# A change to a kernel

A Trainium2 kernel in raw Bass. Each change is traced through the code before it is run; then its result is given, and at the end why.

## The kernel

This version passes the check below. Parts that the changes do not touch are left out, as marked.

~~~python
from contextlib import ExitStack
import concourse.bass as bass
from concourse import mybir
ALU = mybir.AluOpType
ACT = mybir.ActivationFunctionType
AX_X = mybir.AxisListType.X
F32 = mybir.dt.float32
BF16 = mybir.dt.bfloat16
I32 = mybir.dt.int32
P = 128
EPS = 1e-5
TOP_K = 2
def xattn_moe_kernel(nc, x, ctx_in, wq, bq, wo, bo, gate_wt, gate_b, w1, b1, w3, b3, w2, b2,
                     sw1, sb1, sw3, sb3, sw2, sb2, out):
    B, S, D = x.shape
    T = B * S
    NT = T // P
    TB = S // P
    DK = 16
    H = D // DK
    GH = 4
    NG = H // GH
    KC = D // P
    E, _, F = w1.shape
# ... lines 25 to 30 stand in the diff
    ctx_v = ctx_in.rearrange("b (j p) d -> b p j d", p=P)
# ... lines 32 to 39 stand in the diff
        def sem(name):
            return stack.enter_context(nc.semaphore(name))
        xres = sb("xres", [P, NT, D])
        xn = sb("xn", [P, NT, D])
        wq_sb = sb("wq_sb", [P, KC, D])
# ... lines 45 to 47 left out
        ident = sb("ident", [P, P])
# ... lines 49 to 63 left out
        sw13_sb = sb("sw13_sb", [P, KC, 2 * F])
        sw2_sb = sb("sw2_sb", [P, FC, D])
        sb13_sb = sb("sb13_sb", [P, FC, 2])
        gw_sb = sb("gw_sb", [P, KC, E])
        gb_sb = sb("gb_sb", [P, E])
# ... lines 69 to 74 left out
        v_all = arena[:, o:o + V_N].rearrange("p (j g d h) -> p j g d h", j=NT, g=NG, h=GH)
# ... lines 76 to 80 left out
        w2_sb = arena[:, W13_N:W13_N + W2_N].rearrange("p (e c d) -> p e c d", e=E, c=FC)
# ... lines 82 to 91 stand in the diff
            for name, n in parts:
# ... lines 93 to 95 left out
        pb, fb, eb = carve(PB), carve(FB), carve(EB)
# ... lines 97 to 99 left out
        kf = pb["kf"].rearrange("p (k s) -> p k s", k=KC)
# ... lines 101 to 118 stand in the diff
        lex = sb("lex", [P, NT, E])
        sco = sb("sco", [P, NT, E])
        bia = sb("bia", [P, NT, E])
        cand = sb("cand", [P, NT, E])
        oneh = sb("oneh", [P, TOP_K, NT, E])
        rt1 = sb("rt1", [P, NT])
        rt2 = sb("rt2", [P, NT])
        rw = sb("rw", [P, TOP_K, NT])
        selb = sb("selb", [P, NT, E], BF16)
        tri = sb("tri", [P, P], BF16)
        ones_b = sb("ones_b", [P, P], BF16)
        cum = sb("cum", [P, NT + 1, E])
# ... lines 131 to 145 stand in the diff
        s_const = sem("s_const")
# ... lines 147 to 149 left out
        s_sw = sem("s_sw")
        s_zero = sem("s_zero")
        s_ew = sem("s_ew")
# ... lines 153 to 187 left out
        s_norm = sem("s_norm")
        s_gTp = sem("s_gTp")
        s_gT = sem("s_gT")
        s_gp = sem("s_gp")
        s_ge = sem("s_ge")
        s_glp = sem("s_glp")
        s_gl = sem("s_gl")
        s_lsh = sem("s_lsh")
# ... lines 196 to 202 stand in the diff
        s_z1 = sem("s_z1")
        s_h1 = sem("s_h1")
        s_dn1 = sem("s_dn1")
        s_y1 = sem("s_y1")
        s_xb = [sem(f"s_xb{r}") for r in range(2)]
        s_xbp = sem("s_xbp")
        s_xbe = sem("s_xbe")
        s_upa = sem("s_upa")
        s_up = sem("s_up")
        s_upc = sem("s_upc")
# ... lines 213 to 217 left out
        s_oe = sem("s_oe")
        s_os = [sem(f"s_os{r}") for r in range(2)]
        s_g = [sem(f"s_g{r}") for r in range(4)]
        s_fin = sem("s_fin")
        s_out = sem("s_out")
        def loop(eng, lo, hi, body):
            with eng.Fori(lo, hi) as i:
                body(i)
# ... lines 226 to 229 left out
        SR = 7 * DK
# ... lines 231 to 233 left out
        def ring_base(b):
            return PRE + PER + (PER + TB) * (b - 1) if not isinstance(b, int) or b else PRE
# ... lines 236 to 254 left out
        def bank_of(b, k):
            return (ring_base(b if isinstance(b, int) and b == 0 else 1) + k) % 3
        RING_END = ring_base(B - 1) + batch_units(B - 1)[1]
        block = stack.enter_context(nc.Block())
        @block.sync
        def _(sp):
# ... lines 261 to 280 left out
            sp.dma_start(sw13_sb[:, :, 0:F], sw1.rearrange("(k p) f -> p k f", p=P)).then_inc(s_sw, 16)
            sp.dma_start(sw13_sb[:, :, F:2 * F], sw3.rearrange("(k p) f -> p k f", p=P)).then_inc(s_sw, 16)
            sp.dma_start(sw2_sb[:, 0:FC - 1, :], sw2[0:(FC - 1) * P, :].rearrange("(c p) d -> p c d", p=P)).then_inc(s_sw, 16)
            sp.dma_start(sw2_sb[0:FL, FC - 1, :], sw2[(FC - 1) * P:F, :]).then_inc(s_sw, 16)
            sp.dma_start(sw2_sb[FL:FL + 1, FC - 1, :], sb2.rearrange("(a d) -> a d", a=1)).then_inc(s_sw, 16)
            for n, bias in enumerate((sb1, sb3)):
                sp.dma_start(sb13_sb[:, 0:FC - 1, n], bias[0:(FC - 1) * P].rearrange("(c p) -> p c", p=P)).then_inc(s_sw, 16)
# ... lines 288 to 295 stand in the diff
                    sp.dma_start(dram[b].rearrange("(n g) d (h s) -> (g d h) n s", g=NG // KC, s=S),
                                 parts.rearrange("p t k s -> p (t k) s")).then_inc(s, 16)
            def stacks(b, g):
                qd, kd = (dram[b].rearrange("(t g) d s -> g t d s", g=NG)[g] for dram in (q_dram, k_dram))
                for part in range(2):
                    rows = slice(3 * DK * part, 3 * DK * (part + 1))
                    sp.dma_start(q_st[rows, g, :, :].rearrange("p h s -> p (h s)"),
                                 qd[part:part + 1].to_broadcast([3, DK, GH * S])).then_inc(s_st[g], 16)
                    sp.dma_start(k_st[rows, g, :, :].rearrange("p h s -> p (h s)"), kd).then_inc(s_st[g], 16)
                rows = slice(6 * DK, 7 * DK)
# ... lines 306 to 341 left out
            for e in range(E):
                sp.dma_start(w13_sb[:, e, :, 0:F], w1[e].rearrange("(k p) f -> p k f", p=P)).then_inc(s_ew, 16)
                sp.dma_start(w13_sb[:, e, :, F:2 * F], w3[e].rearrange("(k p) f -> p k f", p=P)).then_inc(s_ew, 16)
                sp.dma_start(w2_sb[:, e, 0:FC - 1, :], w2[e, 0:(FC - 1) * P, :].rearrange("(c p) d -> p c d", p=P)).then_inc(s_ew, 16)
            sp.dma_start(w2_sb[0:FL, :, FC - 1, :], w2[:, (FC - 1) * P:F, :].rearrange("e p d -> p e d")).then_inc(s_ew, 16)
            sp.dma_start(w2_sb[FL:FL + 1, :, FC - 1, :], b2.rearrange("(a e) d -> a e d", a=1)).then_inc(s_ew, 16)
# ... lines 348 to 358 stand in the diff
            AHEAD = 4
            for n in range(AHEAD):
                rows_in(n, n % 2)
            def blocks(n, par, r):
                rows_in(n + AHEAD, par)
                results_out(n, par)
            NP = (MAX_BLOCKS - AHEAD) // 2 * 2
            pairs(sp, NP, blocks)
            for n in range(NP, MAX_BLOCKS):
                if n + AHEAD < MAX_BLOCKS:
# ... lines 369 to 375 left out
        def _(pool):
            chain = [0]
            def link(ins):
                chain[0] += 1
                ins.then_inc(s_pool, 1)
                pool.wait_ge(s_pool, chain[0])
# ... lines 382 to 390 left out
            pool.affine_select(out=tri[:, :], in_=tri[:, :], compare_op=ALU.is_gt, fill=0.0, base=0,
                               pattern=[[1, P]], channel_multiplier=-1).then_inc(s_const, 1)
            pool.memset(ones_b[:, :], 1.0).then_inc(s_const, 1)
            pool.iota(iota_e[:, :], [[1, E]], base=-E, channel_multiplier=0,
                      allow_small_or_imprecise_dtypes=True).then_inc(s_const, 1)
            pool.iota(iota_n[:, :], [[1, MAX_BLOCKS]], base=0, channel_multiplier=0,
# ... lines 397 to 402 stand in the diff
            def split(b):
# ... lines 404 to 421 left out
                                 v_all[:, TB * b:TB * b + TB, g, :, :].rearrange("p j d h -> p j h d")).then_inc(s_vg, 1)
# ... lines 423 to 435 stand in the diff
                if j >= 4:
                    pool.wait_ge(s_fin, j - 3)
# ... lines 438 to 444 stand in the diff
                         (s_xbe, 1), (s_h, 2), (s_hT, 1)):
                act.sem_inc(s, n)
            act.wait_ge(s_bq, 16)
            act.activation(bqs_sb[:, :], bq_sb[:, :], ACT.Copy, scale=SCALE).then_inc(s_act, 1)
            def rstd_guess(n):
                act.wait_ge(s_var, n + 1)
                act.activation(lnv[:, :], var[:, :], ACT.Ln).then_inc(s_act, 1)
                act.wait_ge(s_act, n + 2)
                act.activation(y0[:, :], lnv[:, :], ACT.Exp, scale=-0.5).then_inc(s_y0, 1)
# ... lines 454 to 487 left out
            def exps_and_guess(b):
                for g in range(NG):
                    exps(NG * b + g)
# ... lines 491 to 529 stand in the diff
                act.activation(xbT[:, par, :, :], ps[:, 0, 0:D].rearrange("p (k s) -> p k s", k=KC),
                               ACT.Copy).then_inc(s_xbe, 1)
            def h_make(n, par):
                act.wait_ge(s_z, n + 1)
                act.wait_ge(s_hp, n + 1)
                act.activation(e_h[:, par, :], e_z[:, par, :], ACT.Silu).then_inc(s_h, 1)
# ... lines 536 to 548 left out
            NP = (MAX_BLOCKS - 2) // 2 * 2
            pairs(act, NP, blocks)
            for n in range(NP, MAX_BLOCKS):
                h_evac(n, n % 2)
                if n + 2 < MAX_BLOCKS:
# ... lines 554 to 559 stand in the diff
                dve.sem_inc(s, n)
# ... lines 561 to 647 left out
            def outputs_back(i, g, c0):
                dve.wait_ge(s_dve, c0 + 2)
                dve.transpose(aT[:, g, :], tB[:, :, :].rearrange("p a b -> p (a b)")).then_inc(s_norm, 1)
# ... lines 651 to 654 left out
                outputs_back(i, g, c0)
# ... lines 656 to 662 stand in the diff
                    scores_tile(k, k % 3, u, n)
# ... lines 664 to 725 left out
            loop(dve, 1, B - 1, steps)
            steps(B - 1)
            normalise(NG * B - 1, NG - 1, A1 + 3 * (NG * B) - 4)
            for j in range(TB):
                x_one(RING_END + j, (bank_of(1, 0) + (RING_END - ring_base(1)) + j) % 3, TB * (B - 1) + j, j)
            A2 = A1 + 3 * NG * B - 4 + 2
# ... lines 732 to 819 stand in the diff
            def blocks(n, par):
                ex = dve.value_load(blk[0:1, bass.ds(n, 1)], min_val=0, max_val=E - 1)
                dve.wait_ge(s_upa, n + 1)
                if not isinstance(n, int) or n:
                    dve.wait_ge(s_z, n)
                dve.tensor_tensor(e_a[:, :], ps[:, 1 + 2 * par, 0:F], b13_sb[:, ex, 0:F], ALU.add).then_inc(s_dve, 1)
# ... lines 826 to 839 left out
            NP = (MAX_BLOCKS - 1) // 2 * 2
            pairs(dve, NP, pair)
            for n in range(NP, MAX_BLOCKS):
                if n + 1 < MAX_BLOCKS:
# ... lines 844 to 862 stand in the diff
                pe.wait_ge(s_v, 2 * b + 2)
                for c in range(KC):
                    for j in range(TB):
                        ins = pe.transpose(ps[:, 2 + c, P * j:P * j + P], cst[:, par, j, P * c:P * c + P], ident[:, :])
                    ins.then_inc(s_cTp, 1)
                pe.wait_ge(s_xn, b + 1)
                pe.wait_ge(s_xT, 2 * b + 2)
                for c in range(KC):
                    for j in range(TB):
                        ins = pe.transpose(ps[:, c, P * j:P * j + P], xn_tile(b, j, c), ident[:, :])
# ... lines 873 to 894 left out
            def xn_tile(b, j, c):
                return xn[:, TB * b + j, P * c:P * c + P]
# ... lines 897 to 911 left out
            def out_projection(n, bank, j):
                pe.wait_ge(s_rc, n + 1)
                for g in range(NG):
                    ins = pe.matmul(ps[:, BR + bank, 0:D], aT[:, g, P * j:P * j + P], wo_sb[:, g, :],
                                    start=(g == 0), stop=(g == NG - 1))
                ins.then_inc(s_rp, 1)
# ... lines 918 to 933 left out
            def steps(b):
                offs, total = batch_units(b)
                rb = ring_base(b)
                for g in range(NG):
# ... lines 938 to 962 left out
                    if g == 0 and with_wo:
                        pe.wait_ge(s_norm, NG * b)
                        for j in range(TB):
                            out_projection(rb + k, bank_of(b, k), j)
# ... lines 967 to 969 left out
            loop(pe, 1, B - 1, steps)
            steps(B - 1)
# ... lines 972 to 1020 stand in the diff
                    for c in range(FC):
                        rows = P if c < FC - 1 else FL + 1
# ... lines 1023 to 1036 stand in the diff
                pe.wait_ge(s_xb[par], 16 * r + 16)
                pe.wait_ge(s_xbe, n + 1)
                for k in range(KC):
                    ins = pe.transpose(ps[:, 0, P * k:P * k + P], xb[:, par, P * k:P * k + P], ident[:, :])
                ins.then_inc(s_xbp, 1)
            def up(n, par, half, ex):
                if half == 0:
                    pe.wait_ge(s_xbe, n + 2)
                    pe.wait_ge(s_upc, n + 1)
                for k in range(KC):
                    ins = pe.matmul(ps[:, 1 + 2 * par + half, 0:F], xbT[:, par, k, :],
                                    w13_sb[:, ex, k, F * half:F * half + F], start=(k == 0), stop=(k == KC - 1))
                ins.then_inc((s_upa, s_up)[half], 1)
# ... lines 1050 to 1064 left out
            def step(n, par, r):
                if not isinstance(n, int) or n + 1 < MAX_BLOCKS:
                    ex_next = expert_of(n + 1)
                    up(n + 1, 1 - par, 0, ex_next)
                h_transpose(n, par)
                if not isinstance(n, int) or n + 2 < MAX_BLOCKS:
                    x_transpose(n + 2, par, r + 1)
                if not isinstance(n, int) or n + 1 < MAX_BLOCKS:
                    up(n + 1, 1 - par, 1, ex_next)
                down(n, par, expert_of(n))
# ... lines 1075 to 1077 left out
            up(0, 0, 0, ex_first)
            up(0, 0, 1, ex_first)
            NP = (MAX_BLOCKS - 2) // 2 * 2
# ... lines 1081 to 1086 stand in the diff
def kernel(**inputs):
# ... lines 1088 to 1107 left out
~~~

## The check

Each version is built for the chip and then run in the instruction-level simulator with its race detector on. The run must end, and the outputs must be finite and agree with the reference within bounds. A version can fail by a data race, a semaphore race, a deadlock, NaN or inf, wrong values, a read of memory that it has not written, or a refusal by the build. The simulator fills memory that was never written with NaN and refuses most reads of bytes that still belong to an earlier tile.

## Change 1, to the kernel above

~~~diff
--- before.py
+++ after.py
@@ -25,6 +25,9 @@
     FC = -(-F // P)
     FL = F - (FC - 1) * P
     MAX_BLOCKS = (T * TOP_K + E * (P - 1)) // P
+    REG = T + P
+    SPARE = E * REG
+    SPARE_BLOCKS = MAX_BLOCKS - T * TOP_K // P
     assert S == 512 and D == 256 and H == 16 and FL % 32 == 0 and FL < P
     SCALE = float(DK) ** -0.5
     x_v = x.rearrange("b (j p) d -> b p j d", p=P)
@@ -32,8 +35,8 @@
     out_v = out.rearrange("b (j p) d -> (b j) p d", p=P)
     q_dram = nc.dram_tensor("q_parts", (B, 3 * NG, DK, GH * S), BF16).ap()
     k_dram = nc.dram_tensor("k_parts", (B, 3 * NG, DK, GH * S), BF16).ap()
-    xs_dram = nc.dram_tensor("slot_rows", (MAX_BLOCKS * P, D), F32).ap()
-    os_dram = nc.dram_tensor("slot_results", (MAX_BLOCKS * P, D), F32).ap()
+    xs_dram = nc.dram_tensor("slot_rows", (SPARE + SPARE_BLOCKS * P, D), F32).ap()
+    os_dram = nc.dram_tensor("block_results", (MAX_BLOCKS * P, D), F32).ap()
     with ExitStack() as stack:
         def sb(name, shape, dt=F32):
             return stack.enter_context(nc.sbuf_tensor(name, shape, dt))
@@ -82,10 +85,10 @@
         b13_sb = arena[:, W13_N + W2_N:W13_N + W2_N + B13_N].rearrange("p (e f) -> p e f", e=E)
         PB = [("cst", 2 * TB * D), ("xT", KC * S), ("cT", KC * S), ("kf", KC * S), ("qf", KC * S),
               ("qparts", 3 * KC * S // 2), ("kparts", 3 * KC * S // 2)]
-        FB = [("x2T", KC * T), ("lgT", S), ("sa", 2 * S), ("sz", 2 * S), ("shT", FC * S)]
-        EB = [("xb", 2 * D), ("xbT", 2 * D), ("ez", 2 * F), ("eh", 2 * F),
-              ("ehT", 2 * FC * P), ("eo", 2 * D)]
-        assert sum(n for _, n in EB) <= KC * T
+        FB = [("x2T", KC * T), ("lgT", S), ("sa", 2 * S), ("sz", 2 * S), ("shT", FC * S),
+              ("xb", 2 * D), ("eo", 2 * D)]
+        EB = [("xbT", 2 * D), ("ez", 2 * F), ("eh", 2 * F), ("ehT", 2 * FC * P)]
+        assert sum(n for _, n in EB) <= KC * (T - S)
         work = sb("work", [P, max(sum(n for _, n in PB), sum(n for _, n in FB))])
         def carve(parts):
             at, got = 0, {}
@@ -101,18 +104,18 @@
         qf = pb["qf"].rearrange("p (k s) -> p k s", k=KC)
         qparts = pb["qparts"].bitcast(BF16).rearrange("p (t k s) -> p t k s", t=3, k=KC)
         kparts = pb["kparts"].bitcast(BF16).rearrange("p (t k s) -> p t k s", t=3, k=KC)
-        x2T = fb["x2T"].rearrange("p (k t) -> p k t", k=KC)
+        x2T = fb["x2T"].rearrange("p (b k s) -> p b k s", b=B, k=KC)
         lgT = fb["lgT"]
         sh_a = fb["sa"].rearrange("p (r s) -> p r s", r=2)
         sh_z = fb["sz"].rearrange("p (r s) -> p r s", r=2)
         sh_hT = fb["shT"].rearrange("p (c s) -> p c s", c=FC)
-        xb = eb["xb"].rearrange("p (r d) -> p r d", r=2)
+        xb = fb["xb"].rearrange("p (r d) -> p r d", r=2)
         xbT = eb["xbT"].rearrange("p (r k s) -> p r k s", r=2, k=KC)
         e_a, e_c = fb["sa"][:, 0:F], fb["sa"][:, F:2 * F]
         e_z = eb["ez"].rearrange("p (r f) -> p r f", r=2)
         e_h = eb["eh"].rearrange("p (r f) -> p r f", r=2)
         e_hT = eb["ehT"].rearrange("p (r c s) -> p r c s", r=2, c=FC)
-        e_o = eb["eo"].rearrange("p (r d) -> p r d", r=2)
+        e_o = fb["eo"].rearrange("p (r d) -> p r d", r=2)
         gath = fb["x2T"][:, 0:4 * TOP_K * D].rearrange("p (r k d) -> p r k d", r=4, k=TOP_K)
         lg = sb("lg", [P, NT, E])
         lsh = sb("lsh", [P, NT, E])
@@ -131,15 +134,25 @@
         iota_e = sb("iota_e", [P, E])
         iota_n = sb("iota_n", [P, MAX_BLOCKS])
         iota_c = sb("iota_c", [P, NT])
+        iota_r = sb("iota_r", [P, E])
+        iota_p = sb("iota_p", [P, E])
+        cnt = sb("cnt", [P, 2, NT, E])
+        total = sb("total", [P, E])
+        skip = sb("skip", [P, E])
+        rowf = sb("rowf", [P, MAX_BLOCKS])
+        blkrow = sb("blkrow", [P, MAX_BLOCKS], I32)
+        fillf = sb("fillf", [P, E])
+        fill = sb("fill", [P, E], I32)
         cmpc = sb("cmpc", [P, E, NT])
         nblk = sb("nblk", [P, E])
         bend = sb("bend", [P, E + 1])
-        off = sb("off", [P, E])
         cmpn = sb("cmpn", [P, MAX_BLOCKS, E])
         blkf = sb("blkf", [P, MAX_BLOCKS])
         blk = sb("blk", [P, MAX_BLOCKS], I32)
         slotf = sb("slotf", [P, TOP_K, NT])
         slot = sb("slot", [P, TOP_K, NT], I32)
+        shift = sb("shift", [P, E])
+        place = sb("place", [P, TOP_K, NT], I32)
         zrow = sb("zrow", [P, D])
         ps = stack.enter_context(nc.psum_tensor("ps", [P, 8, 512], F32))
         stack.enter_context(nc.allow_non_contiguous_dma(reason="a few bias vectors, one value per partition"))
@@ -196,7 +209,11 @@
         s_lex = sem("s_lex")
         s_sel = sem("s_sel")
         s_cnt = sem("s_cnt")
-        s_route = sem("s_route")
+        s_cntc = sem("s_cntc")
+        s_slots = sem("s_slots")
+        s_fill = sem("s_fill")
+        s_blk = sem("s_blk")
+        s_place = sem("s_place")
         s_scat = sem("s_scat")
         s_up1 = sem("s_up1")
         s_a1 = sem("s_a1")
@@ -288,8 +305,8 @@
                 sp.dma_start(sb13_sb[0:FL, FC - 1, n:n + 1], bias[(FC - 1) * P:F].rearrange("(p a) -> p a", a=1)).then_inc(s_sw, 16)
             sp.dma_start(gw_sb[:, :, :], gate_wt.rearrange("(k p) e -> p k e", p=P)).then_inc(s_sw, 16)
             sp.dma_start(gb_sb[:, :], gate_b.rearrange("(a e) -> a e", a=1).to_broadcast([P, E])).then_inc(s_sw, 16)
-            sp.dma_start(xs_dram.rearrange("(n p) d -> p n d", p=P),
-                         zrow[:, :].rearrange("p (a d) -> p a d", a=1).to_broadcast([P, MAX_BLOCKS, D])).then_inc(s_zero, 16)
+            sp.dma_start(xs_dram[SPARE:SPARE + SPARE_BLOCKS * P, :].rearrange("(n p) d -> p n d", p=P),
+                         zrow[:, :].rearrange("p (a d) -> p a d", a=1).to_broadcast([P, SPARE_BLOCKS, D])).then_inc(s_zero, 16)
             def parts_out(b, par, r):
                 for ready, parts, dram, s in ((s_ks, kparts, k_dram, s_kd), (s_qs, qparts, q_dram, s_qd)):
                     sp.wait_ge(ready, b + 2)
@@ -348,11 +365,14 @@
             for n, bias in enumerate((b1, b3)):
                 sp.dma_start(b13_sb[:, :, n * F:n * F + F],
                              bias.rearrange("(a e) f -> a e f", a=1).to_broadcast([P, E, F])).then_inc(s_ew, 16)
-            sp.wait_ge(s_scat, 16 * TOP_K * NT)
-            sp.wait_ge(s_up1, FC * B)
+            sp.wait_ge(s_blk, 1)
+            sp.wait_ge(s_zero, 16)
+            sp.wait_ge(s_scat, 16 * (TOP_K * NT + E))
+            def first_slot(n):
+                return sp.value_load(blkrow[0:1, bass.ds(n, 1)], min_val=0, max_val=SPARE + (SPARE_BLOCKS - 1) * P)
             def rows_in(n, par):
                 sp.wait_ge(s_xbp, n + 1)
-                sp.dma_start(xb[:, par, :], xs_dram.rearrange("(n p) d -> n p d", p=P)[n]).then_inc(s_xb[par], 16)
+                sp.dma_start(xb[:, par, :], xs_dram[bass.ds(first_slot(n), P), :]).then_inc(s_xb[par], 16)
             def results_out(n, par):
                 sp.wait_ge(s_oe, n + 3)
                 sp.dma_start(os_dram.rearrange("(n p) d -> n p d", p=P)[n], e_o[:, par, :]).then_inc(s_os[par], 16)
@@ -397,6 +417,10 @@
                       allow_small_or_imprecise_dtypes=True).then_inc(s_const, 1)
             pool.iota(iota_c[:, :], [[P, NT]], base=0, channel_multiplier=0,
                       allow_small_or_imprecise_dtypes=True).then_inc(s_const, 1)
+            pool.iota(iota_r[:, :], [[REG, E]], base=0, channel_multiplier=0,
+                      allow_small_or_imprecise_dtypes=True).then_inc(s_const, 1)
+            pool.iota(iota_p[:, :], [[0, E]], base=0, channel_multiplier=1,
+                      allow_small_or_imprecise_dtypes=True).then_inc(s_const, 1)
             link(pool.memset(tB[:, :, :], 0.0))
             pool.memset(tB[:, :, DK:DK + 1], 1.0).then_inc(s_const, 1)
             pool.sem_inc(s_ks, 1)
@@ -423,13 +447,19 @@
             pool.wait_ge(s_v, 2 + 2 * B)
             for i in range(NG * B):
                 v_group(i // NG, i % NG)
-            pool.wait_ge(s_route, 1)
-            pool.wait_ge(s_zero, 16)
-            for j in range(NT):
-                for k in range(TOP_K):
-                    pool.indirect_dma_start(
-                        out=xs_dram, out_offset=bass.IndirectOffsetOnAxis(ap=slot[:, k, j:j + 1], axis=0),
-                        in_=xn[:, j, :], in_offset=None).then_inc(s_scat, 16)
+            for part, tiles in enumerate(((0, NT - TB), (NT - TB, NT))):
+                pool.wait_ge(s_slots, part + 1)
+                for j in range(*tiles):
+                    for k in range(TOP_K):
+                        pool.indirect_dma_start(
+                            out=xs_dram, out_offset=bass.IndirectOffsetOnAxis(ap=slot[:, k, j:j + 1], axis=0),
+                            in_=xn[:, j, :], in_offset=None).then_inc(s_scat, 16)
+            pool.wait_ge(s_fill, 1)
+            for e in range(E):
+                pool.indirect_dma_start(
+                    out=xs_dram, out_offset=bass.IndirectOffsetOnAxis(ap=fill[:, e:e + 1], axis=0),
+                    in_=zrow[:, :], in_offset=None).then_inc(s_scat, 16)
+            pool.wait_ge(s_place, 1)
             pool.wait_ge(s_os[0], 16 * ((MAX_BLOCKS + 1) // 2) + 16)
             pool.wait_ge(s_os[1], 16 * (MAX_BLOCKS // 2) + 16)
             for j in range(NT):
@@ -438,7 +468,7 @@
                 for k in range(TOP_K):
                     pool.indirect_dma_start(
                         out=gath[:, j % 4, k, :], out_offset=None, in_=os_dram,
-                        in_offset=bass.IndirectOffsetOnAxis(ap=slot[:, k, j:j + 1], axis=0)).then_inc(s_g[j % 4], 16)
+                        in_offset=bass.IndirectOffsetOnAxis(ap=place[:, k, j:j + 1], axis=0)).then_inc(s_g[j % 4], 16)
         @block.scalar
         def _(act):
             for s, n in ((s_cT, 2), (s_xT, 2), (s_kf, 2), (s_qf, 2), (s_exp, 2), (s_gT, 2), (s_ge, 1),
@@ -491,39 +521,48 @@
                     if g == 1:
                         rstd_guess(B - 1 + b)
             loop(act, 1, B, exps_and_guess)
-            def g_evac(b):
+            def x2T_evac(b, bank):
                 for c in range(KC):
                     act.wait_ge(s_gTp, 2 * b + c + 1)
-                    act.activation(x2T[:, c, bass.ds(S * b, S)], ps[:, 3 + c, :], ACT.Copy).then_inc(s_gT, 1)
+                    act.activation(x2T[:, b, c, :], ps[:, bank + c, :], ACT.Copy).then_inc(s_gT, 1)
+            def logits_evac(b, bank):
                 act.wait_ge(s_gp, b + 1)
                 act.wait_ge(s_glp, b + 1)
-                act.activation(lgT[0:E, :], ps[0:E, 5, :], ACT.Copy).then_inc(s_ge, 1)
-            g_evac(0)
-            rstd_guess(2 * B - 1)
-            loop(act, 1, B, g_evac)
-            act.wait_ge(s_lsh, 1)
-            act.activation(lex[:, :, :], lsh[:, :, :], ACT.Exp).then_inc(s_lex, 1)
-            def shared(b):
-                def first(c):
-                    n = FC * b + c
-                    rows = P if c < FC - 1 else FL
-                    act.wait_ge(s_up1, n + 1)
-                    act.activation(sh_a[0:rows, c % 2, :], ps[0:rows, 2 * (c % 2), :], ACT.Identity,
-                                   bias=sb13_sb[0:rows, c, 0:1]).then_inc(s_a1, 1)
-                def silu(c):
-                    n = FC * b + c
-                    rows = P if c < FC - 1 else FL
-                    act.wait_ge(s_z1, n + 1)
-                    if c == 0:
-                        act.wait_ge(s_dn1, 4 * b + 4)
-                    act.activation(sh_hT[0:rows, c, :], sh_z[0:rows, c % 2, :], ACT.Silu).then_inc(s_h1, 1)
-                first(0)
-                first(1)
-                silu(0)
-                first(2)
-                silu(1)
-                silu(2)
-            loop(act, 0, B, shared)
+                act.activation(lgT[0:E, :], ps[0:E, bank, :], ACT.Copy).then_inc(s_ge, 1)
+            def exp_logits(part, lo, hi):
+                act.wait_ge(s_lsh, part + 1)
+                act.activation(lex[:, lo:hi, :], lsh[:, lo:hi, :], ACT.Exp).then_inc(s_lex, 1)
+            def sh_first(b, c):
+                rows = P if c < FC - 1 else FL
+                act.wait_ge(s_up1, FC * b + c + 1)
+                act.activation(sh_a[0:rows, c % 2, :], ps[0:rows, 2 * (c % 2), :], ACT.Identity,
+                               bias=sb13_sb[0:rows, c, 0:1]).then_inc(s_a1, 1)
+            def sh_silu(b, c):
+                rows = P if c < FC - 1 else FL
+                act.wait_ge(s_z1, FC * b + c + 1)
+                if c == 0:
+                    act.wait_ge(s_dn1, 4 * b + 4)
+                act.activation(sh_hT[0:rows, c, :], sh_z[0:rows, c % 2, :], ACT.Silu).then_inc(s_h1, 1)
+            def shared(b, after_first=lambda: None):
+                sh_first(b, 0)
+                after_first()
+                sh_first(b, 1)
+                sh_silu(b, 0)
+                sh_first(b, 2)
+                sh_silu(b, 1)
+                sh_silu(b, 2)
+            for b in range(B - 1):
+                x2T_evac(b, 3)
+                logits_evac(b, 5)
+                if b == 0:
+                    rstd_guess(2 * B - 1)
+            exp_logits(0, 0, NT - TB)
+            shared(0)
+            x2T_evac(B - 1, 4)
+            logits_evac(B - 1, 4)
+            shared(1, lambda: exp_logits(1, NT - TB, NT))
+            for b in range(2, B - 1):
+                shared(b)
             def x_evac(n, par):
                 act.wait_ge(s_xbp, n + 3)
                 act.wait_ge(s_up, n + 1)
@@ -554,6 +593,7 @@
                     x_evac(n + 2, n % 2)
                 if n + 1 < MAX_BLOCKS:
                     h_make(n + 1, 1 - n % 2)
+            shared(B - 1)
         @block.vector
         def _(dve):
             for s, n in ((s_v, 2), (s_qs, 1), (s_rc, 3), (s_pvc, 1), (s_gl, 1), (s_y1, 1), (s_upc, 2), (s_oe, 2)):
@@ -656,7 +696,7 @@
             def x_one(n, bank, tile, k):
                 dve.wait_ge(s_rp, n + 1)
                 dve.tensor_tensor(xres[:, tile, :], ps[:, BR + bank, 0:D], xres[:, tile, :], ALU.add).then_inc(s_rc, 1)
-            dve.wait_ge(s_const, 11)
+            dve.wait_ge(s_const, 13)
             for n in range(2):
                 for u in range(GH * TB):
                     k = n * (GH * TB + 1) + u
@@ -732,88 +772,138 @@
             dve.wait_ge(s_rc, 3 + RING_END + TB)
             layer_norm(2 * B - 1, B - 1)
             c = [A2]
-            def logits(b):
+            def logits(b, bank):
                 dve.wait_ge(s_glp, b + 2)
-                dve.tensor_copy(lg[:, bass.ds(TB * b, TB), :],
-                                ps[:, 6, 0:TB * E].rearrange("p (j e) -> p j e", j=TB)).then_inc(s_gl, 1)
-            loop(dve, 0, B, logits)
-            dve.wait_ge(s_gl, 1 + B)
-            dve.wait_ge(s_sw, 16 * 11)
-            def shared(b):
-                for c in range(FC):
-                    n = FC * b + c
-                    rows = P if c < FC - 1 else FL
-                    dve.wait_ge(s_a1, n + 1)
-                    if not isinstance(b, int) or n >= 2:
-                        dve.wait_ge(s_h1, n - 1)
-                    dve.scalar_tensor_tensor(sh_z[0:rows, c % 2, :], ps[0:rows, 2 * (c % 2) + 1, :],
-                                             sb13_sb[0:rows, c, 1:2], sh_a[0:rows, c % 2, :],
-                                             ALU.add, ALU.mult).then_inc(s_z1, 1)
-                for j in range(TB):
-                    dve.wait_ge(s_dn1, 4 * b + j + 5)
-                    if j % 2 == 1:
-                        tile = TB * b + j - 1
-                        dve.tensor_tensor(xres[:, bass.ds(tile, 2), :],
-                                          ps[:, 6 + j // 2, :].rearrange("p (j d) -> p j d", j=2),
-                                          xres[:, bass.ds(tile, 2), :], ALU.add).then_inc(s_y1, 1)
+                dve.tensor_copy(lg[:, TB * b:TB * b + TB, :],
+                                ps[:, bank, 0:TB * E].rearrange("p (j e) -> p j e", j=TB)).then_inc(s_gl, 1)
+            def sh_product(b, c):
+                n = FC * b + c
+                rows = P if c < FC - 1 else FL
+                dve.wait_ge(s_a1, n + 1)
+                if n >= 2:
+                    dve.wait_ge(s_h1, n - 1)
+                dve.scalar_tensor_tensor(sh_z[0:rows, c % 2, :], ps[0:rows, 2 * (c % 2) + 1, :],
+                                         sb13_sb[0:rows, c, 1:2], sh_a[0:rows, c % 2, :],
+                                         ALU.add, ALU.mult).then_inc(s_z1, 1)
+            def sh_add(b, half):
+                tile = TB * b + 2 * half
+                dve.wait_ge(s_dn1, 4 * b + 2 * half + 6)
+                dve.tensor_tensor(xres[:, tile:tile + 2, :],
+                                  ps[:, 6 + half, :].rearrange("p (j d) -> p j d", j=2),
+                                  xres[:, tile:tile + 2, :], ALU.add).then_inc(s_y1, 1)
             def link(ins):
                 c[0] += 1
                 ins.then_inc(s_dve, 1)
                 dve.wait_ge(s_dve, c[0])
-            def over_e(v):
-                return v.rearrange("p (j a) -> p j a", a=1).to_broadcast([P, NT, E])
-            def over_j(v):
-                return v.rearrange("p (a e) -> p a e", a=1).to_broadcast([P, NT, E])
-            link(dve.reduce_max(rt1[:, :], lg[:, :, :], axis=AX_X))
-            dve.tensor_tensor(lsh[:, :, :], lg[:, :, :], over_e(rt1[:, :]), ALU.subtract).then_inc(s_lsh, 1)
-            dve.wait_ge(s_lex, 1)
-            link(dve.reduce_sum(rt1[:, :], lex[:, :, :], axis=AX_X))
-            link(dve.reciprocal(rt2[:, :], rt1[:, :]))
-            link(dve.tensor_tensor(sco[:, :, :], lex[:, :, :], over_e(rt2[:, :]), ALU.mult))
-            link(dve.tensor_tensor(bia[:, :, :], sco[:, :, :], over_j(gb_sb[:, :]), ALU.add))
-            for k in range(TOP_K):
-                link(dve.reduce_max(rt1[:, :], bia[:, :, :], axis=AX_X))
-                link(dve.tensor_tensor(cand[:, :, :], bia[:, :, :], over_e(rt1[:, :]), ALU.is_equal))
-                link(dve.tensor_tensor(cand[:, :, :], cand[:, :, :], over_j(iota_e[:, :]), ALU.mult))
-                link(dve.tensor_reduce(rt2[:, :], cand[:, :, :], AX_X, ALU.min))
-                link(dve.tensor_tensor(oneh[:, k, :, :], over_j(iota_e[:, :]), over_e(rt2[:, :]), ALU.is_equal))
-                link(dve.tensor_tensor(cand[:, :, :], sco[:, :, :], oneh[:, k, :, :], ALU.mult))
-                link(dve.reduce_sum(rw[:, k, :], cand[:, :, :], axis=AX_X))
-                if k + 1 < TOP_K:
-                    link(dve.scalar_tensor_tensor(bia[:, :, :], oneh[:, k, :, :], -3.0e38, bia[:, :, :],
-                                                  ALU.mult, ALU.add))
-            dve.tensor_tensor(selb[:, :, :], oneh[:, 0, :, :], oneh[:, 1, :, :], ALU.add).then_inc(s_sel, 1)
+            def over_e(v, n):
+                return v.rearrange("p (j a) -> p j a", a=1).to_broadcast([P, n, E])
+            def over_j(v, n):
+                return v.rearrange("p (a e) -> p a e", a=1).to_broadcast([P, n, E])
+            def choose(part, lo, hi):
+                n, js = hi - lo, slice(lo, hi)
+                link(dve.reduce_max(rt1[:, js], lg[:, js, :], axis=AX_X))
+                dve.tensor_tensor(lsh[:, js, :], lg[:, js, :], over_e(rt1[:, js], n), ALU.subtract).then_inc(s_lsh, 1)
+                dve.wait_ge(s_lex, part + 1)
+                link(dve.reduce_sum(rt1[:, js], lex[:, js, :], axis=AX_X))
+                link(dve.reciprocal(rt2[:, js], rt1[:, js]))
+                link(dve.tensor_tensor(sco[:, js, :], lex[:, js, :], over_e(rt2[:, js], n), ALU.mult))
+                link(dve.tensor_tensor(bia[:, js, :], sco[:, js, :], over_j(gb_sb[:, :], n), ALU.add))
+                for k in range(TOP_K):
+                    link(dve.reduce_max(rt1[:, js], bia[:, js, :], axis=AX_X))
+                    link(dve.tensor_tensor(cand[:, js, :], bia[:, js, :], over_e(rt1[:, js], n), ALU.is_equal))
+                    link(dve.tensor_tensor(cand[:, js, :], cand[:, js, :], over_j(iota_e[:, :], n), ALU.mult))
+                    link(dve.tensor_reduce(rt2[:, js], cand[:, js, :], AX_X, ALU.min))
+                    link(dve.tensor_tensor(oneh[:, k, js, :], over_j(iota_e[:, :], n), over_e(rt2[:, js], n), ALU.is_equal))
+                    if k + 1 < TOP_K:
+                        link(dve.scalar_tensor_tensor(bia[:, js, :], oneh[:, k, js, :], -3.0e38, bia[:, js, :],
+                                                      ALU.mult, ALU.add))
+                dve.tensor_tensor(selb[:, js, :], oneh[:, 0, js, :], oneh[:, 1, js, :], ALU.add).then_inc(s_sel, 1)
+            def weights(lo, hi):
+                js = slice(lo, hi)
+                for k in range(TOP_K):
+                    link(dve.tensor_tensor(cand[:, js, :], sco[:, js, :], oneh[:, k, js, :], ALU.mult))
+                    link(dve.reduce_sum(rw[:, k, js], cand[:, js, :], axis=AX_X))
+            def places():
+                link(dve.scalar_tensor_tensor(shift[:, :], bend[:, 0:E], float(P), iota_r[:, :], ALU.mult, ALU.subtract))
+                link(dve.tensor_tensor(cand[:, :, :], cnt[:, 0, :, :], cum[:, 0:NT, :], ALU.add))
+                link(dve.tensor_tensor(cand[:, :, :], cand[:, :, :], over_j(shift[:, :], NT), ALU.add))
+                for k in range(TOP_K):
+                    link(dve.tensor_tensor(lsh[:, :, :], cand[:, :, :], oneh[:, k, :, :], ALU.mult))
+                    link(dve.reduce_sum(slotf[:, k, :], lsh[:, :, :], axis=AX_X))
+                dve.tensor_copy(place[:, :, :], slotf[:, :, :]).then_inc(s_place, 1)
+            def take_counts(part, lo, hi):
+                dve.wait_ge(s_cnt, part + 1)
+                n = hi - lo
+                dve.tensor_copy(cnt[:, :, lo:hi, :], ps[:, 7, 0:2 * n * E].rearrange(
+                    "p (a j e) -> p a j e", a=2, j=n)).then_inc(s_cntc, 1)
+                dve.wait_ge(s_cntc, part + 1)
+            def slots(lo, hi):
+                js = slice(lo, hi)
+                for j in range(lo, hi):
+                    link(dve.tensor_tensor(cum[:, j + 1, :], cnt[:, 1, j, :], cum[:, j, :], ALU.add))
+                link(dve.tensor_tensor(cand[:, js, :], cnt[:, 0, js, :], cum[:, js, :], ALU.add))
+                for k in range(TOP_K):
+                    link(dve.tensor_tensor(lsh[:, js, :], cand[:, js, :], oneh[:, k, js, :], ALU.mult))
+                    link(dve.reduce_sum(slotf[:, k, js], lsh[:, js, :], axis=AX_X))
+                dve.tensor_copy(slot[:, :, js], slotf[:, :, js]).then_inc(s_slots, 1)
+            def block_table():
+                link(dve.tensor_tensor(fillf[:, :], cum[:, NT, :], iota_p[:, :], ALU.add))
+                dve.tensor_copy(fill[:, :], fillf[:, :]).then_inc(s_fill, 1)
+                link(dve.tensor_tensor(total[:, :], cum[:, NT, :], cum[:, 0, :], ALU.subtract))
+                link(dve.tensor_tensor(cmpc[:, :, :],
+                                       total[:, :].rearrange("p (e a) -> p e a", a=1).to_broadcast([P, E, NT]),
+                                       iota_c[:, :].rearrange("p (a n) -> p a n", a=1).to_broadcast([P, E, NT]), ALU.is_gt))
+                link(dve.reduce_sum(nblk[:, :], cmpc[:, :, :], axis=AX_X))
+                link(dve.tensor_scalar(skip[:, :], nblk[:, :], -float(P), float(REG), ALU.mult, ALU.add))
+                for e in range(E):
+                    link(dve.tensor_tensor(bend[:, e + 1:e + 2], bend[:, e:e + 1], nblk[:, e:e + 1], ALU.add))
+                link(dve.tensor_tensor(cmpn[:, :, :],
+                                       iota_n[:, :].rearrange("p (n a) -> p n a", a=1).to_broadcast([P, MAX_BLOCKS, E]),
+                                       bend[:, 1:E + 1].rearrange("p (a e) -> p a e", a=1).to_broadcast([P, MAX_BLOCKS, E]),
+                                       ALU.is_ge))
+                link(dve.reduce_sum(blkf[:, :], cmpn[:, :, :], axis=AX_X))
+                link(dve.tensor_scalar_min(blkf[:, :], blkf[:, :], float(E - 1)))
+                link(dve.tensor_copy(blk[:, :], blkf[:, :]))
+                link(dve.tensor_tensor(cmpn[:, :, :], cmpn[:, :, :],
+                                       skip[:, :].rearrange("p (a e) -> p a e", a=1).to_broadcast([P, MAX_BLOCKS, E]),
+                                       ALU.mult))
+                link(dve.reduce_sum(rowf[:, :], cmpn[:, :, :], axis=AX_X))
+                link(dve.scalar_tensor_tensor(rowf[:, :], iota_n[:, :], float(P), rowf[:, :], ALU.mult, ALU.add))
+                dve.tensor_copy(blkrow[:, :], rowf[:, :]).then_inc(s_blk, 1)
+            for b in range(B - 1):
+                logits(b, 6)
+            dve.wait_ge(s_gl, B)
+            dve.wait_ge(s_sw, 16 * 11)
+            choose(0, 0, NT - TB)
             link(dve.memset(sh_hT[96:128, FC - 1, :], 1.0))
-            shared(0)
-            dve.wait_ge(s_cnt, 1)
-            before = ps[:, 4, 0:NT * E].rearrange("p (j e) -> p j e", j=NT)
-            whole = ps[:, 4, NT * E:2 * NT * E].rearrange("p (j e) -> p j e", j=NT)
-            link(dve.memset(cum[:, 0, :], 0.0))
-            for j in range(NT):
-                link(dve.tensor_tensor(cum[:, j + 1, :], whole[:, j, :], cum[:, j, :], ALU.add))
-            link(dve.tensor_tensor(cmpc[:, :, :],
-                                   cum[:, NT, :].rearrange("p (e a) -> p e a", a=1).to_broadcast([P, E, NT]),
-                                   iota_c[:, :].rearrange("p (a n) -> p a n", a=1).to_broadcast([P, E, NT]), ALU.is_gt))
-            link(dve.reduce_sum(nblk[:, :], cmpc[:, :, :], axis=AX_X))
             link(dve.memset(bend[:, 0:1], 0.0))
-            for e in range(E):
-                link(dve.tensor_tensor(bend[:, e + 1:e + 2], bend[:, e:e + 1], nblk[:, e:e + 1], ALU.add))
-            link(dve.tensor_tensor(cmpn[:, :, :],
-                                   iota_n[:, :].rearrange("p (n a) -> p n a", a=1).to_broadcast([P, MAX_BLOCKS, E]),
-                                   bend[:, 1:E + 1].rearrange("p (a e) -> p a e", a=1).to_broadcast([P, MAX_BLOCKS, E]),
-                                   ALU.is_ge))
-            link(dve.reduce_sum(blkf[:, :], cmpn[:, :, :], axis=AX_X))
-            link(dve.tensor_scalar_min(blkf[:, :], blkf[:, :], float(E - 1)))
-            link(dve.tensor_copy(blk[:, :], blkf[:, :]))
-            link(dve.tensor_scalar_mul(off[:, :], bend[:, 0:E], float(P)))
-            link(dve.tensor_tensor(cand[:, :, :], before, cum[:, 0:NT, :], ALU.add))
-            link(dve.tensor_tensor(cand[:, :, :], cand[:, :, :], over_j(off[:, :]), ALU.add))
-            for k in range(TOP_K):
-                link(dve.tensor_tensor(lsh[:, :, :], cand[:, :, :], oneh[:, k, :, :], ALU.mult))
-                link(dve.reduce_sum(slotf[:, k, :], lsh[:, :, :], axis=AX_X))
-            dve.tensor_copy(slot[:, :, :], slotf[:, :, :]).then_inc(s_route, 1)
-            loop(dve, 1, B, shared)
-            dve.wait_ge(s_up1, FC * B)
+            link(dve.tensor_copy(cum[:, 0, :], iota_r[:, :]))
+            for ch in range(FC):
+                sh_product(0, ch)
+            take_counts(0, 0, NT - TB)
+            slots(0, NT - TB)
+            sh_add(0, 0)
+            sh_add(0, 1)
+            logits(B - 1, 5)
+            sh_product(1, 0)
+            dve.wait_ge(s_gl, 1 + B)
+            choose(1, NT - TB, NT)
+            sh_product(1, 1)
+            sh_product(1, 2)
+            take_counts(1, NT - TB, NT)
+            slots(NT - TB, NT)
+            block_table()
+            sh_add(1, 0)
+            sh_add(1, 1)
+            for b in range(2, B - 1):
+                for ch in range(FC):
+                    sh_product(b, ch)
+                if b == 2:
+                    weights(0, NT)
+                    places()
+                sh_add(b, 0)
+                sh_add(b, 1)
+            dve.wait_ge(s_up1, FC * (B - 1))
             link(dve.memset(e_hT[96:128, :, FC - 1, :], 1.0))
             A3 = c[0]
             dve.wait_ge(s_ew, 16 * (3 * E + 4))
@@ -844,19 +934,27 @@
                     blocks(n + 1, 1 - n % 2)
                 results(n, n % 2, n // 2)
             A4 = A3 + MAX_BLOCKS
-            for j in range(NT):
+            def combine(j):
                 dve.wait_ge(s_g[j % 4], 32 * (j // 4) + 32)
                 dve.scalar_tensor_tensor(xres[:, j, :], gath[:, j % 4, 0, :], rw[:, 0, j:j + 1], xres[:, j, :],
                                          ALU.mult, ALU.add).then_inc(s_dve, 1)
                 dve.wait_ge(s_dve, A4 + j + 1)
                 dve.scalar_tensor_tensor(xres[:, j, :], gath[:, j % 4, 1, :], rw[:, 1, j:j + 1], xres[:, j, :],
                                          ALU.mult, ALU.add).then_inc(s_fin, 1)
+            between = {0: [lambda: sh_product(B - 1, 0)], 1: [lambda: sh_product(B - 1, 1)],
+                       2: [lambda: sh_product(B - 1, 2)], 6: [lambda: sh_add(B - 1, 0), lambda: sh_add(B - 1, 1)]}
+            for j in range(NT):
+                if j == NT - TB:
+                    dve.wait_ge(s_y1, 1 + 2 * B)
+                for step in between.get(j, []):
+                    step()
+                combine(j)
         @block.tensor
         def _(pe):
             for s, n in ((s_kp, 2), (s_qp, 2), (s_vp, 2), (s_pv, 2), (s_glp, 1), (s_dn1, 4), (s_xbp, 2),
                          (s_up, 2), (s_hp, 2), (s_o, 2)):
                 pe.sem_inc(s, n)
-            pe.wait_ge(s_const, 11)
+            pe.wait_ge(s_const, 13)
             pe.wait_ge(s_wq, 16)
             def project(b, par, r):
                 pe.wait_ge(s_c[par], 16 * r + 16)
@@ -972,49 +1070,45 @@
             weighted_sum(NG * B - 1, NG - 1, TB - 1)
             pe.wait_ge(s_exp, 2 + 2 * TB * NG * B)
             pe.wait_ge(s_sw, 16 * 11)
-            def router(b):
+            def router_transpose(b, bank):
                 pe.wait_ge(s_xn, B + b + 1)
                 pe.wait_ge(s_gT, 2 * b + 2)
                 for c in range(KC):
                     for j in range(TB):
-                        ins = pe.transpose(ps[:, 3 + c, P * j:P * j + P], xn_tile(b, j, c), ident[:, :])
+                        ins = pe.transpose(ps[:, bank + c, P * j:P * j + P], xn_tile(b, j, c), ident[:, :])
                     ins.then_inc(s_gTp, 1)
+            def router_product(b, bank):
                 pe.wait_ge(s_gT, 2 * b + 4)
                 pe.wait_ge(s_ge, b + 1)
                 for k in range(KC):
-                    ins = pe.matmul(ps[0:E, 5, :], gw_sb[:, k, :], x2T[:, k, bass.ds(S * b, S)],
+                    ins = pe.matmul(ps[0:E, bank, :], gw_sb[:, k, :], x2T[:, b, k, :],
                                     start=(k == 0), stop=(k == KC - 1))
                 ins.then_inc(s_gp, 1)
+            def router_by_token(b, bank):
                 pe.wait_ge(s_ge, b + 2)
                 pe.wait_ge(s_gl, b + 1)
                 for j in range(TB):
-                    ins = pe.transpose(ps[:, 6, E * j:E * j + E], lgT[0:E, P * j:P * j + P], ident[0:E, 0:E])
+                    ins = pe.transpose(ps[:, bank, E * j:E * j + E], lgT[0:E, P * j:P * j + P], ident[0:E, 0:E])
                 ins.then_inc(s_glp, 1)
-            router(0)
-            pe.wait_ge(s_norm, NG * B)
-            for j in range(TB):
-                out_projection(RING_END + j, (bank_of(1, 0) + (RING_END - ring_base(1)) + j) % 3, j)
-            for b in range(1, B):
-                router(b)
-            def counts():
-                pe.wait_ge(s_sel, 1)
-                sel = selb[:, :, :].rearrange("p j e -> p (j e)")
-                pe.matmul(ps[:, 4, 0:NT * E], tri[:, :], sel, start=True, stop=True)
-                pe.matmul(ps[:, 4, NT * E:2 * NT * E], ones_b[:, :], sel, start=True, stop=True).then_inc(s_cnt, 1)
-            def shared(b):
-                def up(c):
-                    n = FC * b + c
-                    rows = P if c < FC - 1 else FL
-                    if not (isinstance(b, int) and b == 0 and c < 2):
-                        pe.wait_ge(s_z1, n - 1)
-                    for half in range(2):
-                        for k in range(KC):
-                            ins = pe.matmul(ps[0:rows, 2 * (c % 2) + half, :],
-                                            sw13_sb[:, k, F * half + P * c:F * half + P * c + rows],
-                                            x2T[:, k, bass.ds(S * b, S)], start=(k == 0), stop=(k == KC - 1))
-                    ins.then_inc(s_up1, 1)
-                for c in range(FC):
-                    up(c)
+            def counts(part, lo, hi):
+                pe.wait_ge(s_sel, part + 1)
+                pe.wait_ge(s_y1, 2 * part + 1)
+                sel = selb[:, lo:hi, :].rearrange("p j e -> p (j e)")
+                n = (hi - lo) * E
+                pe.matmul(ps[:, 7, 0:n], tri[:, :], sel, start=True, stop=True)
+                pe.matmul(ps[:, 7, n:2 * n], ones_b[:, :], sel, start=True, stop=True).then_inc(s_cnt, 1)
+            def sh_up(b, c):
+                n = FC * b + c
+                rows = P if c < FC - 1 else FL
+                if n >= 2:
+                    pe.wait_ge(s_z1, n - 1)
+                for half in range(2):
+                    for k in range(KC):
+                        ins = pe.matmul(ps[0:rows, 2 * (c % 2) + half, :],
+                                        sw13_sb[:, k, F * half + P * c:F * half + P * c + rows],
+                                        x2T[:, b, k, :], start=(k == 0), stop=(k == KC - 1))
+                ins.then_inc(s_up1, 1)
+            def sh_down(b):
                 pe.wait_ge(s_h1, FC * b + FC)
                 pe.wait_ge(s_y1, 2 * b + 1)
                 for j in range(TB):
@@ -1023,14 +1117,40 @@
                         ins = pe.matmul(ps[:, 6 + j // 2, D * (j % 2):D * (j % 2) + D], sh_hT[0:rows, c, P * j:P * j + P],
                                         sw2_sb[0:rows, c, :], start=(c == 0), stop=(c == FC - 1))
                     ins.then_inc(s_dn1, 1)
+            for b in range(B - 1):
+                router_transpose(b, 3)
+                router_product(b, 5)
+                router_by_token(b, 6)
+                if b == 0:
+                    pe.wait_ge(s_norm, NG * B)
+                    for j in range(TB):
+                        out_projection(RING_END + j, (bank_of(1, 0) + (RING_END - ring_base(1)) + j) % 3, j)
             pe.wait_ge(s_rc, 3 + RING_END + TB)
+            sh_up(0, 0)
+            sh_up(0, 1)
+            counts(0, 0, NT - TB)
+            sh_up(0, 2)
+            router_transpose(B - 1, 4)
+            pe.wait_ge(s_gl, B)
+            pe.wait_ge(s_cntc, 1)
+            sh_down(0)
+            router_product(B - 1, 4)
+            sh_up(1, 0)
+            router_by_token(B - 1, 5)
+            sh_up(1, 1)
+            sh_up(1, 2)
+            counts(1, NT - TB, NT)
+            pe.wait_ge(s_cntc, 2)
+            sh_down(1)
+            for b in range(2, B - 1):
+                for c in range(FC):
+                    sh_up(b, c)
+                sh_down(b)
+            pe.wait_ge(s_ew, 16 * (3 * E + 4))
+            pe.wait_ge(s_blk, 1)
             pe.wait_ge(s_gl, 1 + B)
-            shared(0)
-            counts()
-            loop(pe, 1, B, shared)
-            pe.wait_ge(s_ew, 16 * (3 * E + 4))
-            pe.wait_ge(s_y1, 1 + 2 * B)
-            pe.wait_ge(s_z1, FC * B)
+            pe.wait_ge(s_y1, 1 + 2 * (B - 1))
+            pe.wait_ge(s_z1, FC * (B - 1))
             def expert_of(n):
                 return pe.value_load(blk[0:1, bass.ds(n, 1)], min_val=0, max_val=E - 1)
             def x_transpose(n, par, r):
@@ -1081,6 +1201,12 @@
             pairs(pe, NP, step)
             for n in range(NP, MAX_BLOCKS):
                 step(n, n % 2, n // 2)
+            pe.wait_ge(s_xbe, 1 + MAX_BLOCKS)
+            pe.wait_ge(s_upc, 2 + MAX_BLOCKS)
+            for c in range(FC):
+                sh_up(B - 1, c)
+            pe.wait_ge(s_oe, 2 + MAX_BLOCKS)
+            sh_down(B - 1)
 _NAMES = ["x", "ctx_1024", "L0_xattn_Wq", "L0_xattn_bq", "L0_xattn_Wo", "L0_xattn_bo", "L0_ffn_gate_w",
           "L0_ffn_gate_b", "L0_ffn_w1", "L0_ffn_b1", "L0_ffn_w3", "L0_ffn_b3", "L0_ffn_w2", "L0_ffn_b2",
           "L0_ffn_sw1", "L0_ffn_sb1", "L0_ffn_sw3", "L0_ffn_sb3", "L0_ffn_sw2", "L0_ffn_sb2"]
~~~

### Trace

**1. Hunks, in order.**
- Constants REG, SPARE, SPARE_BLOCKS; `slot_rows` becomes one region per expert plus spare blocks; `os_dram` is renamed.
- `xb` and `eo` move from EB to FB; the EB assert is tightened; x2T becomes `(b k s)`.
- New small tensors (cnt, skip, blkrow, fill, place and others); `off` goes.
- `s_route` is replaced by s_cntc, s_slots, s_fill, s_blk, s_place.
- sp: zeroes only the spare rows, new waits, `first_slot`.
- pool: two iotas, scatter in two parts, fill scatters, gathers through `place`.
- act, dve, pe: router and shared FFN unrolled and interleaved (banks 0-7); `shared(B-1)` moves behind the experts; s_const 11 becomes 13.

**2. Sizes.** KC=2, and FC=3 since act runs c=0..2. The memset of rows 96:128 and bias row FL give FL=96, F=352. EB is now 2·256·2 (xbT = 2·D = 512) + 704 + 704 + 768 = 2688. The old assert needed 2688+512+512=3712 ≤ 2T, so B≥4. With B=4 the new limit is 2·1536=3072, which holds. PB is 2048+4·1024+2·1536=9216; FB is 4096+512+1024+1024+1536+1024=9216. `work` does not grow. The small tensors add under 2 KiB if E=8; the full SBUF total is not printed.

**3. Overlays.** Batch 3 of x2T lies at 3072:4096. EB ends at 2688 and gath at 2048, so the late `sh_up(3,c)` still finds its input. xb at 8192 lies on old kparts bytes, but `rows_in` follows `sp.wait_ge(s_blk, 1)`, long after attention. Does the removed `sp.wait_ge(s_up1, FC * B)` matter? It protected x2T from xb, and xb no longer lies there. EB's first DVE write follows `dve.wait_ge(s_up1, FC * (B - 1))`; act's xbT write follows PE transposes issued after all nine early sh_up calls.

**4. Row arithmetic.** REG=2176. `cum[:, 0, :]` is copied from iota_r, so slots are e·2176 + rank. Fill covers count..count+127, at most e·2176+2175, inside the region. A block row is n·128 + Σ(2176−128·nblk) over finished experts, which equals e·2176+(n−bend[e])·128. Past the last expert it is SPARE+(n−total)·128. The total is at least 4096/128=32, so n−total ≤ SPARE_BLOCKS−1, matching `max_val`. Each row read is a token, a fill row or a spare row. `place` is rank + bend·128, which is the row of block n in os_dram. All values stay far below 2^24, as the Trainium skill requires for exact integers in VectorE's fp32 arithmetic.

**5. DRAM ordering.** The pool no longer waits for s_zero. The zero DMA writes from SPARE up; the scatters write below it. Fill and token rows are disjoint, and indices within one DMA are unique. sp reads after `s_zero, 16` and `s_scat, 16 * (TOP_K * NT + E)`: 32+E scatters, each worth 16. Does the fill read zrow too early? The pool waits s_fill, from DVE after s_const 13; the line writing zrow is left out, though sp already used it.

**6. Router, PE against act and DVE.** b=0: transposes into 3,4; product into 5 after s_gT 4; token form into 6. b=1 waits s_gT 4, hence both evacuations. The last batch uses 4,5: `router_by_token(2,6)` waited s_ge 4, so act had read bank 5. `router_product(3,4)` waits s_gT 10, so banks 4 and 5 are free. Bank 5's token form is read by `logits(B - 1, 5)`. sh_down(0) writes bank 6 only after s_gl 4, which is logits(2).

**7. Counts in bank 7.** counts(0) waits s_sel 1; sh_down(0) waits s_cntc 1. counts(1) waits s_y1 3, both adds of batch 0; sh_down(1) waits s_cntc 2. With n=12E and 4E columns, the layout `(a j e)` agrees with the two matmuls.

**8. Slots c%2 across batches.** n=2 and n=3 both use slot 0, yet `dve.wait_ge(s_h1, n - 1)` at n=3 asks only for 2. Could sh_z be overwritten? sh_product(1,0) follows sh_add(0,0), whose s_dn1 6 needs sh_down(0), whose `pe.wait_ge(s_h1, FC * b + FC)` covers silu n=2. PE's sh_up(1,0) also follows sh_down(0), so banks 0 and 1 are read. Batch 2 repeats the order; batch 3 comes much later.

**9. Deadlock, middle section.** Act: shared(0), x2T_evac(3), logits_evac(3), first(1,0), exp(1), first(1,1). DVE: products 0, counts 0, slots, adds 0, logits(3), product(1,0), choose(1). PE: sh_up(0,0), sh_up(0,1), counts(0), sh_up(0,2), transposes, sh_down(0), product, sh_up(1,0), tokens, sh_up(1,1). counts(0) needs choose(0), which needs exp(0), placed before shared(0). product(1,0) needs a1 4, which act gives before exp(1). sh_up(1,2) needs z1 4, given before choose(1). counts(1) needs s_sel 2. Every wait points backwards. b=2 is the one trip of `range(2, B - 1)`, so `weights` and `places` run and s_place is raised.

**10. Experts.** PE reads blk after s_blk 1; the blk copy was linked before that increment. s_y1 7 and s_z1 9 match six adds plus the initial 1 and nine products. s_gl 5 frees bank 5, and bank 4 was read before s_ge 5, which the token form needed.

**11. Tail.** PE's sh_up(3,0) waits s_xbe 1+MAX_BLOCKS and s_upc 2+MAX_BLOCKS, the initial values plus one per block, so banks 0-4 are read. The line raising s_upc is left out. sh_a shares bytes with e_a and e_c: act reaches sh_first(3,0) after h_make of the last block, which waited its s_z. sh_down(3) waits s_oe 2+MAX_BLOCKS and s_h1 12. DVE gives products at j=0,1,2, each before its combine; adds at j=6 wait dn1 18 and 20. act's silu(3,0) wants dn1 16, the 4+12 already there. At j=12, `s_y1, 1 + 2 * B` = 9 equals 1+8, so tiles 12-15 are complete. sh_hT's ones rows lie outside EB and survive.

**12. Counters on DVE.** New products and adds raise z1 and y1, not s_dve, so `c[0]`, A3 and A4 stay exact. slotf is rewritten by `places` after the slot copies; ScalarE and VectorE queues are strict FIFO by the Trainium skill, and many linked operations lie between. The race detector's treatment of that pair is not printed, but nothing there needs an unordered engine.

**13. Weighing.** No fault was found. The riskiest new access is sh_up(3,c) reading x2T after EB and gath have reused the buffer; the `(b k s)` view and `assert sum(n for _, n in EB) <= KC * (T - S)` close it. The remaining doubt lies in left-out lines: other s_const waits, the bank reads behind s_upc and the SBUF total. The forecast is a pass.

Verdict before the run: it passes the check (chance of passing: 82 in 100).

### Result

The version passed the check.

## Why change 1 passed

A near version failed with a data race:

~~~text
RaceCondition: Single-core race (core 0)
WRITE(slot_results) without proper synchronization with prior op WRITE(slot_results) that updates s_os0 to 320, but this WRITE only waited on s_os0 >= 304. Both are SDMA packets (numbered per (queue, engine) ring, over the whole run, in the order their producers registered them): prior is packets on HWDGE queue of SP (qSPDynamicHW) engines 0,1,2,3,4,5,6,7,8,9,10,11,12,13,14,15 (#278 on engine 0); current is packets on HWDGE queue of SP (qSPDynamicHW) engines 0,1,2,3,4,5,6,7,8,9,10,11,12,13,14,15 (#279 on engine 0): same ring (engine 0), but no packet from #278 up to (not including) #279 carrie [cut]
[cut]
~~~

From that version to this one (the hunks that bear on the fault; 7 others are left out):

~~~diff
--- before.py
+++ after.py
@@ -35,6 +36,6 @@
     q_dram = nc.dram_tensor("q_parts", (B, 3 * NG, DK, GH * S), BF16).ap()
     k_dram = nc.dram_tensor("k_parts", (B, 3 * NG, DK, GH * S), BF16).ap()
-    xs_dram = nc.dram_tensor("slot_rows", (SPARE + P, D), F32).ap()
-    os_dram = nc.dram_tensor("slot_results", (SPARE + P, D), F32).ap()
+    xs_dram = nc.dram_tensor("slot_rows", (SPARE + SPARE_BLOCKS * P, D), F32).ap()
+    os_dram = nc.dram_tensor("block_results", (MAX_BLOCKS * P, D), F32).ap()
     with ExitStack() as stack:
         def sb(name, shape, dt=F32):
@@ -371,5 +376,5 @@
             def results_out(n, par):
                 sp.wait_ge(s_oe, n + 3)
-                sp.dma_start(os_dram[bass.ds(first_slot(n), P), :], e_o[:, par, :]).then_inc(s_os[par], 16)
+                sp.dma_start(os_dram.rearrange("(n p) d -> n p d", p=P)[n], e_o[:, par, :]).then_inc(s_os[par], 16)
             AHEAD = 4
             for n in range(AHEAD):
@@ -463,5 +469,5 @@
                     pool.indirect_dma_start(
                         out=gath[:, j % 4, k, :], out_offset=None, in_=os_dram,
-                        in_offset=bass.IndirectOffsetOnAxis(ap=slot[:, k, j:j + 1], axis=0)).then_inc(s_g[j % 4], 16)
+                        in_offset=bass.IndirectOffsetOnAxis(ap=place[:, k, j:j + 1], axis=0)).then_inc(s_g[j % 4], 16)
         @block.scalar
         def _(act):
@@ -818,4 +824,12 @@
                     link(dve.tensor_tensor(cand[:, js, :], sco[:, js, :], oneh[:, k, js, :], ALU.mult))
                     link(dve.reduce_sum(rw[:, k, js], cand[:, js, :], axis=AX_X))
+            def places():
+                link(dve.scalar_tensor_tensor(shift[:, :], bend[:, 0:E], float(P), iota_r[:, :], ALU.mult, ALU.subtract))
+                link(dve.tensor_tensor(cand[:, :, :], cnt[:, 0, :, :], cum[:, 0:NT, :], ALU.add))
+                link(dve.tensor_tensor(cand[:, :, :], cand[:, :, :], over_j(shift[:, :], NT), ALU.add))
+                for k in range(TOP_K):
+                    link(dve.tensor_tensor(lsh[:, :, :], cand[:, :, :], oneh[:, k, :, :], ALU.mult))
+                    link(dve.reduce_sum(slotf[:, k, :], lsh[:, :, :], axis=AX_X))
+                dve.tensor_copy(place[:, :, :], slotf[:, :, :]).then_inc(s_place, 1)
             def take_counts(part, lo, hi):
                 dve.wait_ge(s_cnt, part + 1)
@@ -856,5 +870,4 @@
                 link(dve.reduce_sum(rowf[:, :], cmpn[:, :, :], axis=AX_X))
                 link(dve.scalar_tensor_tensor(rowf[:, :], iota_n[:, :], float(P), rowf[:, :], ALU.mult, ALU.add))
-                link(dve.tensor_scalar_min(rowf[:, :], rowf[:, :], float(SPARE)))
                 dve.tensor_copy(blkrow[:, :], rowf[:, :]).then_inc(s_blk, 1)
             for b in range(B - 1):
~~~

The easiest break was the write order into the result tensor. `results_out(n, par)` waits only `sp.wait_ge(s_oe, n + 3)`, which shows that `e_o` is ready. Nothing there waits for the previous block's store to land.

The passing version stores block n at `os_dram.rearrange("(n p) d -> n p d", p=P)[n]`. Its rows are disjoint for every n, so no order is needed. `places()` turns a token's region row into `rank + 128*bend`, and the gathers read through `place`.

The near version stored at `os_dram[bass.ds(first_slot(n), P), :]`, with `tensor_scalar_min(rowf[:, :], rowf[:, :], float(SPARE))`. Every block past the last expert was therefore clamped to the same rows, SPARE to SPARE+127. The message names two SP writes of `slot_results`, #278 and #279, adjacent on the ring; the prior raises s_os0 to 320, the current has waited only for 304. Likely these are two successive unused blocks.

The rule comes from the message and from the skill's DMA page: two DMAs on one queue that write the same bytes are not ordered by the queue, and a wait for the full completion count orders them. Removing the clamp and indexing results by n removes the shared rows.

The trace in hindsight. The forecast was right. Step 4 came nearest: "the row of block n in os_dram" gives the indexing that keeps stores disjoint, but the trace never asked whether two `results_out` stores could meet, and step 13 named x2T as the riskiest access instead. One figure is false: step 2 writes xbT as 2·256·2, which is 1024; the 512 in its bracket, used in its total, is right. Recounted: EB 512+704+704+768=2688, PB and FB both 9216, dn1 waits 18 and 20, s_y1 9. B=4 and E=8 were inferred, since the shapes are not printed. The pass settles, for the simulator, the doubts over SBUF space, the left-out s_upc line, the zrow write and the slotf rewrite. It settles nothing about the chip.

To carry over. When a change makes block addresses come from data or a clamp, check whether two blocks can name the same DRAM rows; stores issued one after another on one DMA queue need a completion wait or disjoint rows.
